# A change to a kernel

A Trainium2 kernel in raw Bass. Each change is traced through the code before it is run; then its result is given, and at the end why.

## The inputs

The reference program's inputs, by name, type and shape:

~~~text
x: float32 [8, 256, 128]
ctx_1024: float32 [8, 64, 128]
mask_1x1xSxS2_fk1: float32 [1, 1, 256, 64]
mask_BxSxS2_bk1: bool [8, 256, 64]
L0_xattn_wq: float32 [128, 128]
L0_xattn_bq: float32 [128]
L0_xattn_wk: float32 [128, 128]
L0_xattn_bk: float32 [128]
L0_xattn_wv: float32 [128, 128]
L0_xattn_bv: float32 [128]
L0_xattn_wo: float32 [128, 128]
L0_xattn_bo: float32 [128]
L0_ffn_n1_w: float32 [128]
L0_ffn_n2_w: float32 [128]
L0_ffn_wq: float32 [128, 128]
L0_ffn_wk: float32 [128, 128]
L0_ffn_wv: float32 [128, 128]
L0_ffn_wo: float32 [128, 128]
L0_ffn_qn_w: float32 [8]
L0_ffn_kn_w: float32 [8]
L0_ffn_gate_w: float32 [4, 128]
L0_ffn_e0_up: float32 [256, 128]
L0_ffn_e0_down: float32 [128, 256]
L0_ffn_e1_w1: float32 [256, 128]
L0_ffn_e1_w2: float32 [256, 128]
L0_ffn_e1_down: float32 [128, 256]
L0_ffn_e2_l1: float32 [256, 128]
L0_ffn_e2_l2: float32 [256, 256]
L0_ffn_e2_l3: float32 [256, 256]
L0_ffn_e2_l4: float32 [128, 256]
L0_ffn_e3_down: float32 [128, 128]
L0_ffn_e3_up: float32 [256, 128]
L0_ffn_e3_out: float32 [128, 256]
L1_xattn_wq: float32 [16, 128, 64]
L1_xattn_bq: float32 [16, 64]
L1_xattn_wk: float32 [16, 128, 64]
L1_xattn_bk: float32 [16, 64]
L1_xattn_wv: float32 [16, 128, 64]
L1_xattn_bv: float32 [16, 64]
L1_xattn_wo: float32 [1024, 128]
L1_xattn_bo: float32 [128]
L1_ffn_gate_w: float32 [128, 8]
L1_ffn_w1: float32 [8, 128, 512]
L1_ffn_w3: float32 [8, 128, 512]
L1_ffn_w2: float32 [8, 512, 128]
L2_xattn_Wq: float32 [128, 128]
L2_xattn_bq: float32 [128]
L2_xattn_Wk: float32 [128, 128]
L2_xattn_bk: float32 [128]
L2_xattn_Wv: float32 [128, 128]
L2_xattn_bv: float32 [128]
L2_xattn_Wo: float32 [128, 128]
L2_xattn_bo: float32 [128]
L2_ffn_Wg: float32 [8, 128]
L2_ffn_W1: float32 [8, 256, 128]
L2_ffn_W2: float32 [8, 256, 128]
L2_ffn_W3: float32 [8, 128, 256]
L3_xattn_w_cq: float32 [128]
L3_xattn_b_cq: float32 []
L3_xattn_w_c: float32 [128]
L3_xattn_b_c: float32 []
L3_xattn_w_q: float32 [128]
L3_xattn_b_q: float32 []
L3_xattn_W_l: float32 [128, 512]
L3_xattn_b_l: float32 [128]
L3_ffn_gate_w: float32 [64, 128]
L3_ffn_gate_bias: float32 [64]
L3_ffn_eg_w: float32 [64, 64, 128]
L3_ffn_eu_w: float32 [64, 64, 128]
L3_ffn_ed_w: float32 [64, 128, 64]
L3_ffn_sg_w: float32 [128, 128]
L3_ffn_su_w: float32 [128, 128]
L3_ffn_sd_w: float32 [128, 128]
~~~

## The kernel

This version passes the check below. Parts that the changes do not touch are left out, as marked.

~~~python
from contextlib import ExitStack
import concourse.bass as bass
from concourse import mybir
F32 = mybir.dt.float32
F32R = mybir.dt.float32r
BF16 = mybir.dt.bfloat16
U8 = mybir.dt.uint8
ALU = mybir.AluOpType
ACT = mybir.ActivationFunctionType
X = mybir.AxisListType.X
P = 128
B, S, D = 8, 256, 128
KEYS = 64
TILES = B * S // P
TPB = S // P
HEADS = 16
HD = D // HEADS
GROUP = 4
GROUPS = TILES // GROUP
BIG = 1.0e30
EPS_LN, EPS_RMS = 1.0e-5, 1.1920929e-07
KEEP = 32
def wait(eng, sem, value):
    if not isinstance(value, int) or value > 0:
        eng.wait_ge(sem, value)
def ds(i, n):
    return bass.ds(i * n, n)
# ... lines 28 to 30 left out
    def sb(self, name, shape, dt=F32):
        return self.stack.enter_context(self.nc.sbuf_tensor(self.tag + name, shape, dt))
    def ps(self, name, cols=512):
        return self.stack.enter_context(self.nc.psum_tensor(self.tag + name, [P, cols], F32))
    def sem(self, name):
        handle = self.stack.enter_context(self.nc.semaphore(self.tag + name))
        if self.tag:
            SPENT.append(handle.num)
        return handle
# ... lines 40 to 52 left out
def normalise(nc, tag, src, ident, root, out_T, center=True, second=None, out_natural=None, channel_scale=1.0,
# ... lines 54 to 56 left out
    with ExitStack() as stack:
# ... lines 58 to 65 left out
        ps_t = [m.ps(f"ps_t{i}") for i in range(2)]
        E = gate_w.shape[1] if gate_w is not None else 0
# ... lines 68 to 198 left out
HG = 4
ROWS = 3 * HG * HD
SUBSETS = HEADS // HG
PAIR = TPB * P
NA = 8 * HD + 8
def keep_busy(nc, bank, ones, times):
    for _ in range(times):
# ... lines 206 to 226 left out
        for row, part in ((0, 0), (32, 0 if out is self.q else 1), (64, 1 if out is self.q else 0)):
# ... lines 228 to 234 left out
def open_small(nc, tag, x, ident, root, zT, w, st, ctx2T, groupmask, takes, loads=None, arrived=None, ident_loaded=None,
               first=None):
# ... lines 237 to 244 left out
        ps_t = [m.ps(f"ps_t{i}") for i in range(2)]
# ... lines 246 to 254 left out
        cols = lambda g: slice(g * 512, (g + 1) * 512)
# ... lines 256 to 447 left out
def attend_small(nc, tag, x, w, st, ident, ident_r, groupmask, scale, ones_b, mask=None, loads=None):
    RING = 3
# ... lines 450 to 452 left out
        mx = [m.sb(f"mx{i}", [P, TPB, HEADS]) for i in range(2)]
# ... lines 454 to 457 left out
        ps_s = [m.ps(f"ps_s{i}") for i in range(2)]
        ps_t = [m.ps(f"ps_t{i}") for i in range(RING)]
        ps_o = m.ps("ps_o")
# ... lines 461 to 467 left out
        cols = lambda b: slice(b * PAIR, (b + 1) * PAIR)
# ... lines 469 to 536 left out
            def project(n):
                pe.wait_ge(onT_ready, n + 1)
                nc.tensor.matmul(ps_w[:, 0:P], onT[n % 2][:, :], w["wo"][:, :], start=True, stop=True)\
                    .then_inc(w_done, 1)
# ... lines 541 to 643 left out
            def add(n):
                dve.wait_ge(w_done, n + 1)
                dve.wait_ge(bias_added, n + 1)
                nc.vector.tensor_tensor(x[:, n, :], x[:, n, :], ps_w[:, 0:P], ALU.add).then_inc(x_done, 1)
# ... lines 648 to 686 left out
def attend_wide(nc, tag, x, w, zT, kT_all, vT_all, ident, neg, ident_b, loads=None):
    scale = 0.125
    with ExitStack() as stack:
# ... lines 690 to 695 left out
        mx = [m.sb(f"mx{i}", [P, HEADS]) for i in range(2)]
        den = [m.sb(f"den{i}", [P, HEADS]) for i in range(2)]
        pT = [m.sb(f"pT{i}", [P, 8, P]) for i in range(2)]
        ps_q = m.ps("ps_q", 1024)
        ps_s = m.ps("ps_s", 1024)
        ps_t = m.ps("ps_t", 1024)
        ps_v = m.ps("ps_v", 512)
        ps_o = m.ps("ps_o", 512)
# ... lines 704 to 809 left out
        def _(dve):
            def step(t, r, b):
# ... lines 812 to 833 left out
                if live(t, 4):
                    dve.wait_ge(o_done, t - 3)
                    dve.wait_ge(bias_added, t - 3)
                    row = x[:, bass.ds(t - 4, 1), :].rearrange("p a b -> p (a b)")
                    nc.vector.tensor_tensor(row, row, ps_o[:, 0:D], ALU.add).then_inc(x_done, 1)
            rotate(dve, step)
def project_self(nc, tag, w, zT, ident, q_all, k_all, v_all, eps_tile):
    HALF = TILES // 2
    with ExitStack() as stack:
# ... lines 843 to 848 left out
        ps_t = {n: [m.ps(f"ps_{n}{i}") for i in range(2)] for n in "qk"}
# ... lines 850 to 854 left out
        flat = lambda half: ms[:, half.start:half.stop, :].rearrange("p a b -> p (a b)")
# ... lines 856 to 858 left out
        def _(pe):
            def project(t):
                if t >= 2:
                    pe.wait_ge(ms_ready, t - 1)
                nc.tensor.matmul(ps_p[t % 2][:, 0:3 * D], zT[:, t * P:(t + 1) * P], w["wqkv"][:, :],
                                 start=True, stop=True).then_inc(p_done, 1)
# ... lines 865 to 882 left out
        def _(act):
# ... lines 884 to 893 left out
            def high(t):
# ... lines 895 to 923 left out
        def _(dve):
# ... lines 925 to 932 left out
            def low(t):
                dve.wait_ge(high_ready, t + 1)
                for n in "qk":
                    r = low_rows[n]
                    part = out_of[n][r, t, :, :].rearrange("p g c -> p (g c)")
# ... lines 938 to 949 left out
def attend_self(nc, tag, x2, w, q_all, k_all, v_all, ident, groupmask, causal, ident_b):
    scale = float(HD) ** -0.5
    NA = 8 * HD + 8
    CH = 12
    with ExitStack() as stack:
        m = Memory(nc, stack, tag)
        qs = [m.sb(f"qs{i}", [ROWS, HEADS // HG, P], F32R) for i in range(2)]
        keys = m.sb("keys", [ROWS, TPB, HEADS // HG, P])
# ... lines 958 to 960 left out
        mx = [m.sb(f"mx{i}", [P, 4]) for i in range(2)]
# ... lines 962 to 965 left out
        ps_s = [m.ps(f"ps_s{i}") for i in range(2)]
        ps_t = [m.ps(f"ps_t{i}") for i in range(2)]
        ps_o = [m.ps(f"ps_o{i}") for i in range(2)]
# ... lines 969 to 1019 left out
        def _(pool):
            def fill(b):
# ... lines 1022 to 1030 left out
                for kb in range(2):
                    out = vaug[kb][:, :, :].rearrange("p a (h c) -> p (a h) c", c=NA + HD)[:, :, 0:HD]
                    src = v_all[:, bass.ds(b * 2 + kb, 1), :].rearrange("p a (h d) -> p (a h) d", d=HD)
# ... lines 1034 to 1039 left out
        def _(pe):
            def step(n, r, b):
                if alive(n, 0):
# ... lines 1043 to 1050 left out
                    if r < 4:
                        keys = kbd[:, 4 * r:4 * r + 4, 0:P]
                        out3 = out[:, :].rearrange("p (h k) -> p h k", k=P)
                        diag, heads = out3, 4
                    else:
                        keys = kbd[:, 2 * (r - 4):2 * (r - 4) + 2, :]
# ... lines 1057 to 1094 left out
        def _(act):
            def step(n, r, b):
                if alive(n, 2):
                    act.wait_ge(t_done, n - 1)
                    wait(act, pv_done, n - 3)
                    nc.scalar.activation(pT[r % 2][:, :, :].rearrange("p a b -> p (a b)"), ps_t[r % 2][:, :],
                                         ACT.Copy).then_inc(pT_ready, 1)
                if alive(n, 0):
                    act.wait_ge(sub_done, n + 1)
                    nc.scalar.activation(sm[r % 3][:, :], sm[r % 3][:, :], ACT.Exp, scale=scale).then_inc(p_ready, 1)
                if found := finishing(TURN, r, b):
# ... lines 1106 to 1108 left out
                    nc.scalar.activation(onT[:, :], ps_w[:, 0:P], ACT.Copy).then_inc(onT_ready, 1)
            rotate_chunks(act, step, 8)
        @block.vector
        def _(dve):
# ... lines 1113 to 1115 left out
            for kb in range(2):
                ones = vaug[kb][:, :, 0:8 * (NA + 1)].rearrange("p a (h c) -> p a h c", c=NA + 1)
# ... lines 1118 to 1123 left out
            def step(n, r, b):
                if alive(n, 0):
                    heads = 4 if r < 4 else 2
                    dve.wait_ge(s_done, n + 1)
# ... lines 1128 to 1131 left out
                    nc.vector.tensor_tensor(sm[r % 3][:, :].rearrange("p (h k) -> p h k", h=heads), s3,
                                            mx[r % 2][:, 0:heads].unsqueeze(2).broadcast_to([P, heads, 512 // heads]),
                                            ALU.subtract).then_inc(sub_done, 1)
                if found := finishing(NORMALISE, r, b):
# ... lines 1136 to 1140 left out
                    dve.drain()
                    nc.vector.tensor_tensor(on[:, :].rearrange("p (a h d) -> p a h d", a=2, d=HD),
                                            halves[:, :, 0:8 * HD].rearrange("p a (h d) -> p a h d", d=HD),
                                            rden[:, :, :].unsqueeze(3).broadcast_to([P, 2, 8, HD]), ALU.mult)\
                        .then_inc(on_ready, 1)
                if found := finishing(ADD, r, b):
                    par, tile = found
                    dve.wait_ge(w_done, tile + 1)
# ... lines 1149 to 1309 stand in the diff
    rest, key = m.sb("g_rest", sh), m.sb("g_key", sh)
    mx, s1, s2 = m.sb("g_mx", [P, TILES]), m.sb("g_s1", [P, TILES]), m.sb("g_s2", [P, TILES])
    wide = lambda t: t[:, :].unsqueeze(2).broadcast_to(sh)
    ranks = rank[:, 0:E].unsqueeze(1).broadcast_to(sh)
    def first_of_max(values, out):
        nc.vector.tensor_reduce(mx[:, :], values, X, ALU.max)
        dve.drain()
        nc.vector.tensor_tensor(key[:, :, :], values, wide(mx), ALU.is_equal)
# ... lines 1318 to 1325 left out
    nc.vector.tensor_tensor(e[:, :, :], L[:, :, :], wide(mx), ALU.subtract).then_inc(dve_sem, 1)
# ... lines 1327 to 1346 left out
    last = nc.vector.tensor_tensor(G[:, :, :], sel[:, :, :], wide(s2), ALU.mult)
# ... lines 1348 to 1350 left out
class StreamedExperts:
    NAMES = ("w1", "w3", "w2")
    def __init__(self, nc, m, zero, E, NF, w1, w3, w2):
        self.nc, self.zero, self.E, self.NF, self.src = nc, zero, E, NF, (w1, w3, w2)
        slots = lambda n, dt: [m.sb(f"{n}_{i}", [P, NF * P], dt) for i in range(2)]
        self.raw = {n: slots(n, F32) for n in self.NAMES}
        self.high = {n: slots(n + "h", F32R) for n in self.NAMES}
        self.low = {n: slots(n + "l", F32R) for n in self.NAMES}
        self.loaded = [m.sem(f"w_loaded{i}") for i in range(2)]
        self.low_made = m.sem("low_made")
    def load(self, sp, p, e):
        for name, src in zip(self.NAMES, self.src):
            sp.dma_start(self.raw[name][e][:, :], src[bass.ds(p * 2 + e, 1)].rearrange("a p n -> p (a n)"))\
                .then_inc(self.loaded[e], 16)
    def split_step(self, pool, e, i):
        name = self.NAMES[i % 3]
        raw, high, low = (w[name][e][:, :] for w in (self.raw, self.high, self.low))
# ... lines 1368 to 1372 left out
        last = self.nc.gpsimd.tensor_tensor(low, raw, high, ALU.subtract)
# ... lines 1374 to 1387 left out
def experts_gated(nc, tag, x, z, L, rank, weights, ident, gates_dram, room, then_load=None):
    E, NF = weights.E, weights.NF
    U = 2 * GROUPS * NF
    K = 2 * GROUPS
    RING = 4
# ... lines 1393 to 1402 left out
    with ExitStack() as stack:
# ... lines 1404 to 1413 left out
        ps_a = [m.ps(f"ps_a{i}") for i in range(2)]
        ps_b = [m.ps(f"ps_b{i}") for i in range(2)]
        ps_y = [m.ps(f"ps_y{i}") for i in range(2)]
        ps_t = [m.ps(f"ps_t{i}") for i in range(2)]
# ... lines 1418 to 1431 left out
        def _(sp):
            def fetch_gate(p, k):
                src = gates_dram[bass.ds(p * 2 + k // GROUPS, 1), k % GROUPS * 512:(k % GROUPS + 1) * 512]
# ... lines 1435 to 1456 left out
            def add(p, k):
                pool.wait_ge(scale_done, p * K + k + 1)
                cols = slice(k % GROUPS * 512, (k % GROUPS + 1) * 512)
                nc.gpsimd.tensor_tensor(room[:, cols], room[:, cols], scaled[k % 2][:, :], ALU.add).then_inc(summed, 1)
# ... lines 1461 to 1533 left out
        def _(act):
# ... lines 1535 to 1544 left out
            def high(p, u):
# ... lines 1546 to 1598 left out
BATCH = 3
# ... lines 1600 to 1603 left out
class SortedWeights:
    RAW = 4
    def __init__(self, nc, m, NF, w1, w3, w2):
        self.nc, self.NF, self.src = nc, NF, (w1, w3, w2)
        self.F = NF * P
        self.span = 2 * self.F
        self.raw = [m.sb(f"raw{i}", [P, 3 * self.F]) for i in range(self.RAW)]
        self.high, self.low, self.down = (m.sb(n, [P, SORT_E * self.span], F32R) for n in ("high", "low", "down"))
        self.loaded = [m.sem(f"loaded{i}") for i in range(self.RAW)]
        self.high_made, self.low_made = m.sem("high_made"), m.sem("low_made")
    def load(self, sp, e):
        for i, src in enumerate(self.src):
# ... lines 1616 to 1624 left out
    def views(self, e):
        raw = self.raw[e % self.RAW]
        cols = slice(e * self.span, (e + 1) * self.span)
# ... lines 1628 to 1630 left out
    def make_high(self, act, e):
        up, down, high, _, down_high, _ = self.views(e)
        act.wait_ge(self.loaded[e % self.RAW], 48 * (e // self.RAW + 1))
        self.nc.scalar.activation(high, up, ACT.Copy)
        self.nc.scalar.activation(down_high, down, ACT.Copy).then_inc(self.high_made, 1)
    def make_low(self, dve, e):
        up, down, high, low, down_high, down_low = self.views(e)
        dve.wait_ge(self.high_made, e + 1)
        self.nc.vector.tensor_tensor(low, up, high, ALU.subtract)
        self.nc.vector.tensor_tensor(down_low, down, down_high, ALU.subtract).then_inc(self.low_made, 1)
def experts_sorted(nc, tag, x, L, rank, sort, weights, ident, rows, drams, prefilled, signals, then_load=None):
    NF, F = weights.NF, weights.F
    E = SORT_E
    CELLS = TILES * E
# ... lines 1645 to 1647 left out
    with ExitStack() as stack:
        m = Memory(nc, stack, tag)
        sh = [P, TILES, E]
        first, second, rest, key, place = (m.sb(n, sh) for n in ("first", "second", "rest", "key", "place"))
        chosen = m.sb("chosen", sh, BF16)
        mx1, mx2, top, share1, share2 = (m.sb(n, [P, TILES]) for n in ("mx1", "mx2", "top", "share1", "share2"))
# ... lines 1654 to 1667 left out
        part = [m.sb(f"part{i}", [P, D]) for i in range(2)]
# ... lines 1669 to 1683 left out
        ps_r, ps_c = ps_z[:, 0:CELLS], ps_y[:, 0:CELLS]
# ... lines 1685 to 1696 left out
        def _(sp):
# ... lines 1698 to 1707 left out
            for g in range(GROUPS):
                for k in range(PICKS):
                    first_row = k * B * S + g * GROUP * P
                    src = y_dram[first_row:first_row + GROUP * P, :].rearrange("(t p) d -> p t d", p=P)
# ... lines 1712 to 1743 left out
        def _(pe):
            pe.wait_ge(chosen_ready, 1)
            cells = chosen[:, :, :].rearrange("p t e -> p (t e)")
            nc.tensor.matmul(ps_c, sort["ones"], cells, start=True, stop=True)
            nc.tensor.matmul(ps_r, sort["upper"], cells, start=True, stop=False, skip_group_check=True)
            for t in range(1, TILES):
                last = nc.tensor.matmul(ps_r[:, t * E:], sort["ones"], cells[:, 0:CELLS - t * E], start=False,
                                        stop=t == TILES - 1, skip_group_check=True)
# ... lines 1752 to 1779 left out
            def down(j, off):
# ... lines 1781 to 1783 left out
                for f in range(NF):
                    hh, hl = (t[j % 2][:, f * P:(f + 1) * P] for t in (h_high, h_low))
                    both, one = (weights.down[:, bass.ds(off + f * 2 * D, n)] for n in (2 * D, D))
# ... lines 1787 to 1841 left out
        def _(dve):
            wide = lambda t: t[:, :].unsqueeze(2).broadcast_to(sh)
# ... lines 1844 to 1937 left out
def experts_mixed(nc, tag, x, x2, w, zT, L, rank):
    HID = ("a0", "a1", "u0", "u1", "b0", "b1", "g0", "v0", "g1", "v1", "c0", "c1", "d0", "p0", "p1")
    ORDER = HID[:13] + ("y0", "p0", "p1", "y1", "y2", "y3")
    ACT_OPS = ("a0", "a1", "u0", "u1", "b0", "b1", "g0", "g1", "c0", "c1", "d0", "p0", "p1")
    NB = 5
# ... lines 1943 to 1946 left out
    with ExitStack() as stack:
# ... lines 1948 to 1957 left out
        bank = {n: ps_h[i % NB] for i, n in enumerate(HID)}
# ... lines 1959 to 2001 left out
        def _(act):
            act.wait_ge(logits_shifted, 1)
            e_flat = gate_exp[:, :, :].rearrange("p a b -> p (a b)")
            nc.scalar.activation(e_flat, e_flat, ACT.Exp).then_inc(gates_exp, 1)
# ... lines 2006 to 2013 left out
        def _(dve):
            top2_gates(nc, m, dve, gates_exp, logits_shifted, L, gate_exp, G, 4, rank, 1.0e-8)
            def group(g):
# ... lines 2017 to 2025 left out
                for e in range(4):
                    dve.wait_ge(down_done, g * 4 + e + 1)
                    for j in range(GROUP):
                        row = x2[:, bass.ds(g * GROUP + j, 1), KEEP:D].rearrange("p a b -> p (a b)")
                        last = nc.vector.scalar_tensor_tensor(
                            out=row, in0=ps_y[e % 2][:, j * D + KEEP:(j + 1) * D],
                            scalar=G[:, bass.ds(g * GROUP + j, 1), e], in1=row, op0=ALU.mult, op1=ALU.add)
                    last.then_inc(added, 1)
                    dve.drain()
            first_then_others(dve, group)
            nc.vector.tensor_tensor(x[:, :, :], x[:, :, :], x2[:, :, :], ALU.add)
class ManyExperts:
    PIECES = 4
# ... lines 2039 to 2067 stand in the diff
    BLOCKS = (E * W) // P + 1
    SHARED = BLOCKS - 1
    PAIRS = E // 2
    SLOTS = 4
    SENTINEL = 3.0e38
    turned_gates = room[0:E, :]
    with ExitStack() as stack:
        m = Memory(nc, stack, tag)
        s = [m.sb(f"s{i}", [P, 512]) for i in range(3)]
        h = [m.sb(f"h{i}", [P, 512]) for i in range(3)]
        h_parts = [[m.sb(f"h_{part}{i}", [P, 512], F32R) for part in ("high", "low")] for i in range(3)]
        y = m.sb("y", [P, 512])
        gate = [m.sb(f"gate{i}", [P, 512]) for i in range(SLOTS)]
# ... lines 2081 to 2087 stand in the diff
        ps_b = [m.ps(f"ps_b{i}") for i in range(3)]
        ps_g = m.ps("ps_g")
        ps_y = m.ps("ps_y")
        gate_loaded = [m.sem(f"gate_loaded{i}") for i in range(SLOTS)]
        gates_stored = [m.sem(f"gates_stored{g}") for g in range(GROUPS)]
        (scores_ready, gates_ready, gates_turned, gates_out, a_done, b_done, s_ready, h_ready, g_ready, high_ready,
         low_ready, down_done, y_out, y_turned, added) = (m.sem(n) for n in (
             "scores_ready", "gates_ready", "gates_turned", "gates_out", "a_done", "b_done", "s_ready", "h_ready",
# ... lines 2096 to 2114 left out
        def _(sp):
            def fetch(g, pair):
                for e in range(2):
                    src = gates_dram[2 * pair + e:2 * pair + e + 1, ds(g, 512)].partition_broadcast(W)
                    sp.dma_start(gate[pair % SLOTS][e * W:(e + 1) * W, :], src).then_inc(gate_loaded[pair % SLOTS], 16)
            def group(g):
                for pair in range(PAIRS):
                    if pair >= SLOTS or not isinstance(g, int):
                        sp.wait_ge(g_ready, g * PAIRS + pair - SLOTS + 1)
# ... lines 2124 to 2131 left out
        def _(pe):
# ... lines 2133 to 2140 left out
            def step(n, c, g):
                if alive(n, 0):
# ... lines 2143 to 2146 left out
                    for bank, w, done in ((ps_a, weights.gate, a_done), (ps_b, weights.up, b_done)):
                        three_passes(nc, bank[c % 3][:, :], [part[:, cols] for part in w], rhs).then_inc(done, 1)
# ... lines 2149 to 2165 left out
        def _(act):
# ... lines 2167 to 2185 left out
            def high(n, c, g, lag):
# ... lines 2187 to 2206 left out
        def _(dve):
            flat = lambda a: a.rearrange("p a b -> p (a b)")
# ... lines 2209 to 2244 left out
            def step(n, c, g):
                if alive(n, 0):
                    dve.wait_ge(s_ready, n + 1)
                    dve.wait_ge(b_done, n + 1)
# ... lines 2249 to 2251 left out
                if alive(n, 1):
                    k, _ = of(c, g, 1)
                    dve.wait_ge(high_ready, n)
                    nc.vector.tensor_tensor(h_parts[k % 3][1][:, :], h[k % 3][:, :], h_parts[k % 3][0][:, :],
                                            ALU.subtract).then_inc(low_ready, 1)
# ... lines 2257 to 2264 left out
def arrive(nc, sem, value):
    with nc.Block() as block:
        @block.sync
        def _(sp):
            sp.wait_ge(sem, value)
def build(nc, A, out):
    with ExitStack() as top:
        m = Memory(nc, top)
        x = m.sb("x", [P, TILES, D])
        zT = m.sb("zT", [P, TILES * P])
        ident = m.sb("ident", [P, P])
# ... lines 2276 to 2278 left out
        until = m.sb("until", [P, SORT_E, SORT_E])
        starts = m.sb("starts", [1, BLOCKS])
        blank = m.sb("blank", [P, ROW])
        prefilled = m.sem("prefilled")
        groupmask = m.sb("groupmask", [ROWS, HG])
        ones = m.sb("ones", [1, P])
        zero = m.sb("zero", [P, 1])
# ... lines 2286 to 2292 stand in the diff
        two_way = {n: m.sb("L3" + n, sh) for n, sh in (
            ("w_cq", [P, 1]), ("w_c", [P, 1]), ("w_q", [P, 1]), ("b_cq", [P, 1]), ("b_c", [P, 1]), ("b_q", [P, 1]),
            ("wl", [P, 4, D]), ("b_l", [P, D]))}
        gate1, gate2 = m.sb("gate1", [P, 8]), m.sb("gate2", [P, 8])
        gate3 = m.sb("gate3", [P, 64])
        bias3 = m.sb("bias3", [P, 64])
        x_loaded = [m.sem(f"x_loaded{g}") for g in range(GROUPS)]
        ident_loaded, soonest_loaded, first_loaded, soon_loaded, later_loaded = (m.sem(n) for n in (
            "ident_loaded", "soonest_loaded", "first_loaded", "soon_loaded", "later_loaded"))
        stored = m.sem("stored")
        sorted_dram = [nc.dram_tensor(f"sorted{i}", (BLOCKS * P, ROW), F32).ap() for i in range(1)]
        y_dram = [nc.dram_tensor(f"sorted_y{i}", (PICKS * B * S, D), F32).ap() for i in range(1)]
        drams = list(zip(sorted_dram, y_dram))
        signals = [(m.sem(f"scattered{i}"), [m.sem(f"y_stored{i}_{r}") for r in range(4)]) for i in range(1)]
# ... lines 2307 to 2309 left out
        gates_dram = nc.dram_tensor("gates_by_expert", (64, B * S), F32).ap()
# ... lines 2311 to 2343 left out
        ctx_rows = mf.sb("ctx_rows", [P, B * KEYS // P, D])
        whole = lambda tile: tile[tuple(slice(None) for _ in tile.shape)]
        soonest = [(ctx_rows, A["ctx"].rearrange("(t p) d -> p t d", p=P)), (small0["wk"], A["L0wk"]),
                   (small0["bk"], A["L0bk"]), (small0["wq"], A["L0wq"]), (small0["bq"], A["L0bq"])]
        first = [(t, A["L0" + k]) for k, t in small0.items() if k in ("wv", "bv")]
        first += [(takes, A["takes"]), (eye2, A["eye2"]), (mask0, A["mask0"].rearrange("(t p) k -> p t k", p=P)),
                  (groupmask, A["groupmask"]), (causal, A["causal"]), (upper, A["upper"]),
# ... lines 2351 to 2357 stand in the diff
        later += [(gate2, A["gate2"]), (gate3, A["gate3"]), (bias3, A["bias3"])]
        with nc.Block() as block:
            @block.sync
            def _(sp):
                for g in range(GROUPS):
                    tiles = slice(g * GROUP, (g + 1) * GROUP)
                    sp.dma_start(x[:, tiles, :], A["x"].rearrange("(t p) d -> p t d", p=P)[:, tiles, :])\
                        .then_inc(x_loaded[g], 16)
                    if g == 0:
                        sp.dma_start(ident[:, :], A["ident"]).then_inc(ident_loaded, 16)
            @block.scalar
            def _(act):
                for tile, src in soonest:
                    act.dma_start(tile[tuple(slice(None) for _ in tile.shape)], src).then_inc(soonest_loaded, 16)
# ... lines 2372 to 2381 left out
        def load(tiles, loaded, blanks=()):
            def program(sp):
                for tile, src in tiles:
                    sp.dma_start(whole(tile), src).then_inc(loaded, 16)
                for dram in blanks:
                    sp.dma_start(dram.rearrange("(b p) c -> p b c", p=P),
                                 blank[:, :].unsqueeze(1).broadcast_to([P, BLOCKS, ROW])).then_inc(prefilled, 16)
            return program
        idn = ident[:, :]
# ... lines 2391 to 2440 left out
        with ExitStack() as stack:
            mw = Memory(nc, stack, "w1_")
            weights = SortedWeights(nc, mw, 4, A["L1w1"], A["L1w3"], A["L1w2"])
# ... lines 2444 to 2455 left out
        many = ManyExperts(nc, m, 66 * 64, A["L3eg"], A["L3eu"], A["L3ed"])
        with ExitStack() as stack:
            mw = Memory(nc, stack, "w2_")
            weights = StreamedExperts(nc, mw, zero[:, 0:1], 8, 2, A["L2w1"], A["L2w3"], A["L2w2"])
            z = [mw.sb(n, [P, TILES * P], F32R) for n in ("z_high", "z_low")]
            normalise(nc, "n7_", x, idn, root_ln, zT, gate_w=gate2, logits=logits[8], then=ACT.Exp, parts=z,
                      loads=weights.first_loads, meanwhile=weights.first_splits)
            experts_gated(nc, "e2_", x, z, logits[8], rank, weights, idn, gates_dram, zT,
                          lambda sp: many.load_piece(sp, 0))
# ... lines 2465 to 2471 stand in the diff
        experts_many(nc, "e3_", x, z, logits[64], bias3[:, :], many, idn,
                     gates_dram, zT)
        finish()
def lay_out(i):
    import numpy as np
    c = lambda a: np.ascontiguousarray(a)
    rows = lambda v: c(np.broadcast_to(v.reshape(1, -1), (P, v.size)))
# ... lines 2479 to 2541 left out
~~~

## The check

Each version is built for the chip and then run in the instruction-level simulator with its race detector on. The run must end, and the outputs must be finite and agree with the reference within bounds. A version can fail by a data race, a semaphore race, a deadlock, NaN or inf, wrong values, a read of memory that it has not written, or a refusal by the build. The simulator fills memory that was never written with NaN and refuses most reads of bytes that still belong to an earlier tile.

## Change 1, to the kernel above

~~~diff
--- before.py
+++ after.py
@@ -1149,161 +1149,205 @@
                     row = x2[:, bass.ds(tile, 1), KEEP:D].rearrange("p a b -> p (a b)")
                     nc.vector.tensor_tensor(row, row, ps_w[:, P + KEEP:2 * P], ALU.add).then_inc(x_done, 1)
             rotate_chunks(dve, step, 8)
-def attend_two_way(nc, tag, x, w, zT, ctxT, ctx_nat, ident, ones, many):
+def attend_two_way(nc, tag, x, w, zT, ctxT, ctx2, ident, many):
+    PAIRS = B // 2
+    W = 2 * S
     with ExitStack() as stack:
         m = Memory(nc, stack, tag)
-        R = m.sb("R", [P, B * KEYS + KEYS])
-        qrow = m.sb("qrow", [P, B * KEYS])
+        many.second_room(m)
+        R = m.sb("R", [P, B * KEYS])
         wq_bc = m.sb("wq_bc", [P, P])
         const = m.sb("const", [P, 1])
-        NS = 4
-        seqs = range(NS)
-        a = [m.sb(f"a{i}", [P, TPB, KEYS]) for i in seqs]
-        mx = [m.sb(f"mx{i}", [P, TPB]) for i in seqs]
-        rs = [m.sb(f"rs{i}", [P, TPB]) for i in seqs]
-        aT = [m.sb(f"aT{i}", [KEYS, S]) for i in seqs]
-        row = [m.sb(f"row{i}", [1, S]) for i in seqs]
-        one = [m.sb(f"one{i}", [1, 2]) for i in seqs]
-        c2q = [m.sb(f"c2q{i}", [P, S]) for i in seqs]
-        prod = [m.sb(f"prod{i}", [P, S]) for i in seqs]
-        tmp = [m.sb(f"tmp{i}", [P, S]) for i in seqs]
-        q2c = [m.sb(f"q2c{i}", [P, 1]) for i in seqs]
-        w14 = [m.sb(f"w14{i}", [P, D]) for i in seqs]
-        ps_s = [m.ps(f"ps_s{i}") for i in seqs]
-        ps_a = [m.ps(f"ps_a{i}") for i in seqs]
-        ps_c, ps_q = ps_a, ps_s[NS - 1]
-        (wq_ready, qrow_done, set_up, s_done, sub_done, exp_done, a_ready, a_turned, aT_ready,
-         row_sub, row_exp, row_ready, c_done, c2q_ready, ready, o_done, x_done, bias_added) = (m.sem(n) for n in (
-             "wq_ready", "qrow_done", "set_up", "s_done", "sub_done", "exp_done", "a_ready",
-             "a_turned", "aT_ready", "row_sub", "row_exp", "row_ready", "c_done", "c2q_ready", "ready",
-             "o_done", "x_done", "bias_added"))
+        pick = m.sb("pick", [B, B, P])
+        a = m.sb("a", [P, TILES, KEYS])
+        mx, mxc, rs = (m.sb(n, [P, TILES]) for n in ("mx", "mxc", "rs"))
+        aT = m.sb("aT", [P, B * P])
+        row = m.sb("row", [B, S])
+        top, total = m.sb("top", [B, 1]), m.sb("total", [B, 1])
+        tmp = m.sb("tmp", [P, W])
+        q2c = m.sb("q2c", [P, 2])
+        w14 = [m.sb(f"w14{i}", [P, 2, D]) for i in range(2)]
+        prod = [m.sb(f"prod{i}", [P, W]) for i in range(2)]
+        c2q = [m.sb(f"c2q{i}", [P, W]) for i in range(2)]
+        ps_s = [m.ps(f"ps_s{i}") for i in range(2)]
+        ps_t = [m.ps(f"ps_t{i}") for i in range(2)]
+        ps_x, ps_b, ps_c, ps_o = (m.ps(n) for n in ("ps_x", "ps_b", "ps_c", "ps_o"))
+        spread_in, turned_in, out_in = (ps_b, ps_s[0]), ((ps_c, ps_s[1]), (ps_x, ps_t[1])), (ps_o, ps_t[0])
+        (wq_ready, set_up, pick_ready, s_done, mx_ready, sub_done, exp_done, a_ready, a_turned, aT_ready, mx_turned,
+         row_sub, row_exp, row_ready, b_done, w14_ready, c_done, c2q_ready, prod_ready, o_done, x_done, bias_added) = (
+             m.sem(n) for n in (
+                 "wq_ready", "set_up", "pick_ready", "s_done", "mx_ready", "sub_done", "exp_done", "a_ready", "a_turned",
+                 "aT_ready", "mx_turned", "row_sub", "row_exp", "row_ready", "b_done", "w14_ready", "c_done",
+                 "c2q_ready", "prod_ready", "o_done", "x_done", "bias_added"))
         block = stack.enter_context(nc.Block())
+        half_tiles = lambda h: slice(h * TILES // 2, (h + 1) * TILES // 2)
+        pair_cols = lambda p: slice(p * W, (p + 1) * W)
+        by_tile = lambda cols, j: cols.rearrange("p (i j c) -> p i j c", j=TPB, c=P)[:, :, j, :]
+        one_tile = lambda bank: bank[:, 0:2 * P].rearrange("p (i c) -> p i c", c=P)
         block.sync(many.loads)
         @block.gpsimd
         def _(pool):
-            for i in range(B // NS):
-                for t in range(i * NS * TPB, (i + 1) * NS * TPB):
-                    last = nc.gpsimd.tensor_tensor(x[:, t, :], x[:, t, :], w["b_l"][:, :], ALU.add)
-                last.then_inc(bias_added, 1)
-                for piece in (2 * i, 2 * i + 1):
-                    many.make_low(pool, piece)
+            many.make_low(pool, 0)
+            for t in range(TILES):
+                nc.gpsimd.tensor_tensor(x[:, t, :], x[:, t, :], w["b_l"][:, :], ALU.add).then_inc(bias_added, 1)
+            for piece in range(1, many.PIECES):
+                many.make_low(pool, piece)
         @block.tensor
         def _(pe):
             pe.wait_ge(wq_ready, 1)
-            nc.tensor.matmul(ps_q[:, :], wq_bc[:, :], ctxT[:, :], start=True, stop=True).then_inc(qrow_done, 1)
+            for h in range(2):
+                keys = ctxT[:, h * B * KEYS // 2:(h + 1) * B * KEYS // 2].rearrange("p (b k) -> p b k", k=KEYS)
+                nc.tensor.matmul(ps_s[h][:, :].rearrange("p (b j k) -> p b j k", j=TPB, k=KEYS), wq_bc[:, :],
+                                 keys.unsqueeze(2).broadcast_to([P, B // 2, TPB, KEYS]), start=True, stop=False,
+                                 skip_group_check=True)
             pe.wait_ge(set_up, 1)
-            for i in range(B // NS):
-                for r in seqs:
-                    wait(pe, x_done, (i - 1) * NS + r + 1)
+            for h in range(2):
+                for i in range(TILES // 2):
+                    t = h * TILES // 2 + i
+                    b = t // TPB
+                    last = nc.tensor.matmul(ps_s[h][:, i * KEYS:(i + 1) * KEYS], zT[:, t * P:(t + 1) * P],
+                                            R[:, b * KEYS:(b + 1) * KEYS], start=False, stop=True, skip_group_check=True)
+                last.then_inc(s_done, 1)
+            pe.wait_ge(mx_ready, 2)
+            for j in range(TPB):
+                last = nc.tensor.transpose(ps_x[0:B, j * P:(j + 1) * P],
+                                           mxc[:, :].rearrange("p (b j) -> p j b", j=TPB)[:, j, :], ident)
+            last.then_inc(mx_turned, 1)
+            for h in range(2):
+                pe.wait_ge(a_ready, h + 1)
+                for i in range(B // 2):
+                    b = h * B // 2 + i
+                    last = nc.tensor.transpose(ps_t[h][:, i * P:(i + 1) * P],
+                                               a[:, TPB * b:TPB * b + TPB, :].rearrange("p j k -> p (j k)"), ident)
+                last.then_inc(a_turned, 1)
+            def spread_rows(p):
+                wait(pe, w14_ready, p - 1)
+                for i in range(2):
+                    last = nc.tensor.matmul(spread_in[p % 2][:, i * S:(i + 1) * S], pick[:, 2 * p + i, :], row[:, :],
+                                            start=True, stop=True)
+                last.then_inc(b_done, 1)
+            def mix_keys(p):
+                pe.wait_ge(aT_ready, p // 2 + 1)
+                wait(pe, c2q_ready, p - 1)
+                wait(pe, prod_ready, p - 1)
+                for i in range(2):
+                    b = 2 * p + i
                     for j in range(TPB):
-                        last = nc.tensor.matmul(ps_s[r][:, j * P:(j + 1) * P], zT[:, (i * NS + r) * S + j * P:(i * NS + r) * S + (j + 1) * P],
-                                                R[:, bass.ds((i * NS + r) * KEYS, 2 * KEYS)], start=True, stop=True)
-                    last.then_inc(s_done, 1)
-                for r in seqs:
-                    pe.wait_ge(a_ready, i * NS + r + 1)
-                    for j in range(TPB):
-                        nc.tensor.transpose(ps_a[r][0:1, S + j * P:S + (j + 1) * P], mx[r][:, j:j + 1], ident)
-                    for j in range(TPB):
-                        last = nc.tensor.transpose(ps_a[r][0:KEYS, j * P:(j + 1) * P], a[r][:, j, :], ident)
-                    last.then_inc(a_turned, 1)
-                for r in seqs:
-                    pe.wait_ge(aT_ready, i * NS + r + 1)
-                    pe.wait_ge(row_sub, i * NS + r + 1)
-                    nc.tensor.matmul(ps_c[r][:, 0:S], ctx_nat[:, i * NS + r, :], aT[r][:, :], start=True, stop=True)
-                    pe.wait_ge(row_ready, i * NS + r + 1)
-                    nc.tensor.matmul(ps_c[r][:, S:2 * S], ones, row[r][:, :], start=True, stop=True)\
-                        .then_inc(c_done, 1)
-                for r in seqs:
-                    pe.wait_ge(ready, i * NS + r + 1)
-                    for j in range(TPB):
-                        cols = slice(j * P, (j + 1) * P)
-                        out = ps_s[r][:, S + j * P:S + (j + 1) * P]
-                        nc.tensor.matmul(out, zT[:, (i * NS + r) * S + j * P:(i * NS + r) * S + (j + 1) * P], w14[r][:, :], start=True, stop=False)
-                        nc.tensor.matmul(out, c2q[r][:, cols], w["wl"][:, 1, :], start=False, stop=False)
-                        last = nc.tensor.matmul(out, prod[r][:, cols], w["wl"][:, 2, :], start=False, stop=True)
-                    last.then_inc(o_done, 1)
+                        half = slice(j * KEYS, (j + 1) * KEYS)
+                        last = nc.tensor.matmul(turned_in[p % 2][j][:, i * P:(i + 1) * P], ctx2[half, b, :],
+                                                aT[half, b * P:(b + 1) * P], start=True, stop=True)
+                last.then_inc(c_done, 1)
+            def project(p):
+                wait(pe, x_done, p - 1)
+                pe.wait_ge(c2q_ready, p + 1)
+                pe.wait_ge(w14_ready, p + 1)
+                pe.wait_ge(prod_ready, p + 1)
+                for i in range(2 * TPB):
+                    out, cols = out_in[p % 2][:, i * D:(i + 1) * D], slice(i * P, (i + 1) * P)
+                    t = 2 * TPB * p + i
+                    nc.tensor.matmul(out, zT[:, t * P:(t + 1) * P], w14[p % 2][:, i // TPB, :], start=True, stop=False)
+                    nc.tensor.matmul(out, c2q[p % 2][:, cols], w["wl"][:, 1, :], start=False, stop=False)
+                    last = nc.tensor.matmul(out, prod[p % 2][:, cols], w["wl"][:, 2, :], start=False, stop=True)
+                last.then_inc(o_done, 1)
+            pe.wait_ge(pick_ready, 1)
+            pe.wait_ge(row_ready, 1)
+            for p in range(PAIRS + 1):
+                if p < PAIRS:
+                    spread_rows(p)
+                    mix_keys(p)
+                if p > 0:
+                    project(p - 1)
         @block.scalar
         def _(act):
-            for i in range(B // NS):
-                for r in seqs:
-                    act.wait_ge(sub_done, i * NS + r + 1)
-                    flat = a[r][:, :, :].rearrange("p a b -> p (a b)")
-                    nc.scalar.activation(flat, flat, ACT.Exp).then_inc(exp_done, 1)
-                for r in seqs:
-                    act.wait_ge(a_turned, i * NS + r + 1)
-                    nc.scalar.activation(aT[r][:, :], ps_a[r][0:KEYS, 0:S], ACT.Copy).then_inc(aT_ready, 1)
-                    act.wait_ge(row_sub, i * NS + r + 1)
-                    nc.scalar.activation(row[r][:, :], row[r][:, :], ACT.Exp).then_inc(row_exp, 1)
-                many.make_high(act, 2 * i + 1)
-                for r in seqs:
-                    act.wait_ge(c_done, i * NS + r + 1)
-                    nc.scalar.activation(c2q[r][:, :], ps_c[r][:, 0:S], ACT.Copy).then_inc(c2q_ready, 1)
-                if i < B // NS - 1:
-                    many.make_high(act, 2 * i + 2)
+            nc.scalar.activation(pick[:, :, :], ident[0:B, 0:B].unsqueeze(2).broadcast_to([B, B, P]), ACT.Copy)\
+                .then_inc(pick_ready, 1)
+            for h in range(2):
+                act.wait_ge(sub_done, h + 1)
+                flat = a[:, half_tiles(h), :].rearrange("p t k -> p (t k)")
+                nc.scalar.activation(flat, flat, ACT.Exp).then_inc(exp_done, 1)
+            act.wait_ge(row_sub, 1)
+            nc.scalar.activation(row[:, :], row[:, :], ACT.Exp).then_inc(row_exp, 1)
+            for h in range(2):
+                act.wait_ge(a_turned, h + 1)
+                nc.scalar.activation(aT[:, h * B * P // 2:(h + 1) * B * P // 2], ps_t[h][:, :], ACT.Copy)\
+                    .then_inc(aT_ready, 1)
+            def turned_keys(p):
+                act.wait_ge(c_done, p + 1)
+                wait(act, o_done, p - 1)
+                for j in range(TPB):
+                    last = nc.scalar.activation(by_tile(c2q[p % 2][:, :], j), one_tile(turned_in[p % 2][j]), ACT.Copy)
+                last.then_inc(c2q_ready, 1)
+            many.make_high(act, 1)
+            for p in range(PAIRS):
+                turned_keys(p)
+                if p == 1:
+                    many.make_high(act, 2)
+            many.make_high(act, 3)
         @block.vector
         def _(dve):
-            nc.vector.tensor_copy(wq_bc[:, :], w["w_q"][:, 0:1].broadcast_to([P, P]))
-            nc.vector.tensor_tensor(const[:, :], w["b_q"][:, 0:1], w["b_c"][:, 0:1], ALU.add).then_inc(wq_ready, 1)
-            nc.vector.tensor_scalar(R[:, 0:B * KEYS], ctxT[:, :], w["w_cq"][:, 0:1], w["w_c"][:, 0:1],
-                                    ALU.mult, ALU.add)
-            nc.vector.memset(R[:, B * KEYS:], 0.0)
+            nc.vector.tensor_copy(wq_bc[:, :], w["w_q"][:, 0:1].broadcast_to([P, P])).then_inc(wq_ready, 1)
+            nc.vector.tensor_tensor(const[:, :], w["b_q"][:, 0:1], w["b_c"][:, 0:1], ALU.add)
+            nc.vector.tensor_scalar(R[:, :], ctxT[:, :], w["w_cq"][:, 0:1], w["w_c"][:, 0:1], ALU.mult, ALU.add)\
+                .then_inc(set_up, 1)
             dve.drain()
             nc.vector.tensor_tensor(const[:, :], const[:, :], w["b_cq"][:, 0:1], ALU.add)
+            wide = lambda tile, h: tile[:, half_tiles(h)].unsqueeze(2).broadcast_to([P, TILES // 2, KEYS])
+            for h in range(2):
+                dve.wait_ge(s_done, h + 1)
+                scores = ps_s[h][:, :].rearrange("p (t k) -> p t k", k=KEYS)
+                nc.vector.tensor_reduce(mx[:, half_tiles(h)], scores, X, ALU.max)
+                dve.drain()
+                nc.vector.tensor_scalar(mxc[:, half_tiles(h)], mx[:, half_tiles(h)], const[:, 0:1], None, ALU.add)\
+                    .then_inc(mx_ready, 1)
+                dve.drain()
+                nc.vector.scalar_tensor_tensor(out=a[:, half_tiles(h), :], in0=scores, scalar=const[:, 0:1],
+                                               in1=wide(mxc, h), op0=ALU.add, op1=ALU.subtract).then_inc(sub_done, 1)
+            def normalise_keys(h):
+                dve.wait_ge(exp_done, h + 1)
+                nc.vector.reduce_sum(rs[:, half_tiles(h)], a[:, half_tiles(h), :], X)
+                dve.drain()
+                nc.vector.reciprocal(rs[:, half_tiles(h)], rs[:, half_tiles(h)])
+                dve.drain()
+                nc.vector.tensor_tensor(a[:, half_tiles(h), :], a[:, half_tiles(h), :], wide(rs, h), ALU.mult)\
+                    .then_inc(a_ready, 1)
+            dve.wait_ge(mx_turned, 1)
+            nc.vector.tensor_reduce(top[:, :], ps_x[0:B, 0:S], X, ALU.max)
             dve.drain()
-            dve.wait_ge(qrow_done, 1)
-            nc.vector.tensor_scalar(qrow[:, :], ps_q[:, :], const[:, 0:1], None, ALU.add).then_inc(set_up, 1)
+            nc.vector.tensor_scalar(row[:, :], ps_x[0:B, 0:S], top[:, 0:1], None, ALU.subtract).then_inc(row_sub, 1)
+            normalise_keys(0)
+            dve.wait_ge(row_exp, 1)
+            nc.vector.reduce_sum(total[:, :], row[:, :], X)
             dve.drain()
-            for i in range(B // NS):
-                for r in seqs:
-                    dve.wait_ge(s_done, i * NS + r + 1)
-                    nc.vector.tensor_tensor(a[r][:, :, :],
-                                            ps_s[r][:, 0:S].rearrange("p (j k) -> p j k", k=P)[:, :, 0:KEYS],
-                                            qrow[:, ds(i * NS + r, KEYS)].unsqueeze(1).broadcast_to([P, TPB, KEYS]),
-                                            ALU.add)
-                    dve.drain()
-                    nc.vector.tensor_reduce(mx[r][:, :], a[r][:, :, :], X, ALU.max)
-                    dve.drain()
-                    nc.vector.tensor_tensor(a[r][:, :, :], a[r][:, :, :],
-                                            mx[r][:, :].unsqueeze(2).broadcast_to([P, TPB, KEYS]), ALU.subtract)\
-                        .then_inc(sub_done, 1)
-                for r in seqs:
-                    dve.wait_ge(exp_done, i * NS + r + 1)
-                    nc.vector.reduce_sum(rs[r][:, :], a[r][:, :, :], X)
-                    dve.drain()
-                    nc.vector.reciprocal(rs[r][:, :], rs[r][:, :])
-                    dve.drain()
-                    nc.vector.tensor_tensor(a[r][:, :, :], a[r][:, :, :],
-                                            rs[r][:, :].unsqueeze(2).broadcast_to([P, TPB, KEYS]), ALU.mult)\
-                        .then_inc(a_ready, 1)
-                for r in seqs:
-                    dve.wait_ge(aT_ready, i * NS + r + 1)
-                    nc.vector.tensor_reduce(one[r][:, 0:1], ps_a[r][0:1, S:2 * S], X, ALU.max)
-                    dve.drain()
-                    nc.vector.tensor_scalar(row[r][:, :], ps_a[r][0:1, S:2 * S], one[r][:, 0:1], None, ALU.subtract)\
-                        .then_inc(row_sub, 1)
-                for r in seqs:
-                    dve.wait_ge(row_exp, i * NS + r + 1)
-                    nc.vector.reduce_sum(one[r][:, 1:2], row[r][:, :], X)
-                    dve.drain()
-                    nc.vector.reciprocal(one[r][:, 1:2], one[r][:, 1:2])
-                    dve.drain()
-                    nc.vector.tensor_scalar(row[r][:, :], row[r][:, :], one[r][:, 1:2], None, ALU.mult)\
-                        .then_inc(row_ready, 1)
-                for r in seqs:
-                    dve.wait_ge(c2q_ready, i * NS + r + 1)
-                    nc.vector.tensor_tensor(tmp[r][:, :], zT[:, ds(i * NS + r, S)], ps_c[r][:, S:2 * S], ALU.mult)
-                    dve.drain()
-                    nc.vector.reduce_sum(q2c[r][:, :], tmp[r][:, :], X)
-                    dve.drain()
-                    nc.vector.scalar_tensor_tensor(out=w14[r][:, :], in0=w["wl"][:, 3, :], scalar=q2c[r][:, 0:1],
-                                                   in1=w["wl"][:, 0, :], op0=ALU.mult, op1=ALU.add)
-                    nc.vector.tensor_tensor(prod[r][:, :], zT[:, ds(i * NS + r, S)], c2q[r][:, :], ALU.mult).then_inc(ready, 1)
-                dve.wait_ge(bias_added, i + 1)
-                for r in seqs:
-                    dve.wait_ge(o_done, i * NS + r + 1)
-                    xs = x[:, bass.ds((i * NS + r) * TPB, TPB), :]
-                    nc.vector.tensor_tensor(xs, xs, ps_s[r][:, S:2 * S].rearrange("p (j d) -> p j d", d=D), ALU.add)\
-                        .then_inc(x_done, 1)
+            nc.vector.reciprocal(total[:, :], total[:, :])
+            dve.drain()
+            nc.vector.tensor_scalar(row[:, :], row[:, :], total[:, 0:1], None, ALU.mult).then_inc(row_ready, 1)
+            normalise_keys(1)
+            def add(p):
+                dve.wait_ge(o_done, p + 1)
+                dve.wait_ge(bias_added, 2 * TPB * (p + 1))
+                xs = x[:, 2 * TPB * p:2 * TPB * (p + 1), :]
+                nc.vector.tensor_tensor(xs, xs, out_in[p % 2][:, :].rearrange("p (t d) -> p t d", d=D), ALU.add)\
+                    .then_inc(x_done, 1)
+            for p in range(PAIRS):
+                dve.wait_ge(b_done, p + 1)
+                nc.vector.tensor_tensor(tmp[:, :], zT[:, pair_cols(p)], spread_in[p % 2][:, :], ALU.mult)
+                dve.drain()
+                nc.vector.reduce_sum(q2c[:, :], tmp[:, :].rearrange("p (b s) -> p b s", s=S), X)
+                dve.drain()
+                wait(dve, o_done, p - 1)
+                for i in range(2):
+                    last = nc.vector.scalar_tensor_tensor(out=w14[p % 2][:, i, :], in0=w["wl"][:, 3, :],
+                                                          scalar=q2c[:, i:i + 1], in1=w["wl"][:, 0, :],
+                                                          op0=ALU.mult, op1=ALU.add)
+                last.then_inc(w14_ready, 1)
+                dve.wait_ge(c_done, p + 1)
+                for j in range(TPB):
+                    last = nc.vector.tensor_tensor(by_tile(prod[p % 2][:, :], j), by_tile(zT[:, pair_cols(p)], j),
+                                                   one_tile(turned_in[p % 2][j]), ALU.mult)
+                last.then_inc(prod_ready, 1)
+                if p > 0:
+                    add(p - 1)
+            add(PAIRS - 1)
 def top2_gates(nc, m, dve, act_sem, dve_sem, L, e, G, E, rank, eps, done=None):
     sh = [P, TILES, E]
     sel, pick = m.sb("g_sel", sh), m.sb("g_pick", sh)
@@ -2039,29 +2083,36 @@
     def __init__(self, nc, m, cols, eg, eu, ed):
         self.nc, self.src = nc, (eg, eu, ed)
         self.piece = cols // self.PIECES
-        self.raw = [m.sb(n + "_raw", [P, self.piece]) for n in ("eg", "eu", "ed")]
-        self.loaded, self.high_made, self.low_made = (m.sem(n) for n in ("loaded", "high_made", "low_made"))
+        self.raw = [[m.sb(n + "_raw", [P, self.piece]) for n in ("eg", "eu", "ed")]]
+        self.loaded = [m.sem(f"loaded{i}") for i in range(2)]
+        self.high_made, self.low_made = m.sem("high_made"), m.sem("low_made")
     def make_room(self, m):
         self.gate, self.up, self.down = self.parts = [
             [m.sb(n + part, [P, self.piece * self.PIECES], F32R) for part in ("_high", "_low")]
             for n in ("eg", "eu", "ed")]
+    def second_room(self, m):
+        self.raw.append([m.sb(n + "_raw", [P, self.piece]) for n in ("eg", "eu", "ed")])
     def load_piece(self, sp, i):
-        for raw, src in zip(self.raw, self.src):
-            sp.dma_start(raw[:, :], src[:, bass.ds(i * self.piece, self.piece)]).then_inc(self.loaded, 16)
+        for raw, src in zip(self.raw[i % 2], self.src):
+            sp.dma_start(raw[:, :], src[:, bass.ds(i * self.piece, self.piece)]).then_inc(self.loaded[i % 2], 16)
     def loads(self, sp):
-        for i in range(1, self.PIECES):
-            sp.wait_ge(self.low_made, i)
+        self.load_piece(sp, 1)
+        for i in range(2, self.PIECES):
+            sp.wait_ge(self.low_made, i - 1)
             self.load_piece(sp, i)
     def make_high(self, act, i):
-        act.wait_ge(self.loaded, i * 48 + 48)
-        for raw, (high, _) in zip(self.raw, self.parts):
+        act.wait_ge(self.loaded[i % 2], 48 * (i // 2 + 1))
+        for raw, (high, _) in zip(self.raw[i % 2], self.parts):
             last = self.nc.scalar.activation(high[:, bass.ds(i * self.piece, self.piece)], raw[:, :], ACT.Copy)
         last.then_inc(self.high_made, 1)
     def make_low(self, pool, i):
         pool.wait_ge(self.high_made, i + 1)
-        for raw, (high, low) in zip(self.raw, self.parts):
-            cols = bass.ds(i * self.piece, self.piece)
-            last = self.nc.gpsimd.tensor_tensor(low[:, cols], raw[:, :], high[:, cols], ALU.subtract)
+        part = self.piece // 3
+        for raw, (high, low) in zip(self.raw[i % 2], self.parts):
+            for k in range(3):
+                cols = bass.ds(i * self.piece + k * part, part)
+                last = self.nc.gpsimd.tensor_tensor(low[:, cols], raw[:, k * part:(k + 1) * part], high[:, cols],
+                                                    ALU.subtract)
         last.then_inc(self.low_made, 1)
 def experts_many(nc, tag, x, z, L, bias, weights, ident, gates_dram, room):
     E, W, GRP = 64, 64, 8
@@ -2081,7 +2132,7 @@
         G = m.sb("G", [P, TILES, E])
         grp = m.sb("grp", [P, TILES, 12])
         grp_rest = m.sb("grp_rest", [P, TILES, 12])
-        cand, rest = (raw[:, 0:TILES * (E + 2)].rearrange("p (t e) -> p t e", e=E + 2) for raw in weights.raw[0:2])
+        cand, rest = (raw[:, 0:TILES * (E + 2)].rearrange("p (t e) -> p t e", e=E + 2) for raw in weights.raw[0][0:2])
         top = m.sb("top", [P, TILES, 8])
         den = m.sb("den", [P, TILES])
         ps_a = [m.ps(f"ps_a{i}") for i in range(3)]
@@ -2286,7 +2337,7 @@
         eps = m.sb("eps", [P, 3])
         logits = {E: m.sb(f"logits{E}", [P, TILES, E]) for E in (4, 8)}
         ctxT = m.sb("ctxT", [P, B * KEYS])
-        ctx_nat = m.sb("ctx_nat", [KEYS, B, D])
+        ctx_nat = m.sb("ctx_nat", [P, B, D])
         small2 = {n: m.sb("L2" + n, sh) for n, sh in (
             ("wq", [P, D]), ("wk", [P, D]), ("wv", [P, D]), ("wo", [P, D]), ("bq", [P, 1]), ("bk", [P, 1]),
             ("bv", [P, D]), ("bo", [P, D]))}
@@ -2351,7 +2402,7 @@
                   (mask1, A["mask1"].rearrange("(t p) k -> p t k", p=P)), (small0["wo"], A["L0wo"]),
                   (small0["bo"], A["L0bo"])]
         soon = [(rank, A["rank"]), (until, A["until"].rearrange("p (a b) -> p a b", b=SORT_E)), (starts, A["starts"]),
-                (ctx_nat, A["ctx"].rearrange("(b k) d -> k b d", k=KEYS))]
+                *((ctx_nat[half * KEYS:(half + 1) * KEYS, :, :], A["ctx"].rearrange("(b k) d -> k b d", k=KEYS)) for half in range(2))]
         soon += [(t, A["L0f" + k]) for k, t in self_w.items()] + [(t, A["L1" + k]) for k, t in wide1.items()]
         soon += [(gate1, A["gate1"])]
         later = [(t, A["L2" + k]) for k, t in small2.items()] + [(t, A["L3" + k]) for k, t in two_way.items()]
@@ -2465,7 +2516,7 @@
         clear_spent(nc)
         many.make_room(m)
         normalise(nc, "n8_", x, idn, root_ln, zT, then=ACT.Exp, before=lambda act: many.make_high(act, 0))
-        attend_two_way(nc, "t3_", x, two_way, zT, ctxT, ctx_nat, idn, ones[:, :], many)
+        attend_two_way(nc, "t3_", x, two_way, zT, ctxT, ctx_nat, idn, many)
         z = [m.sb(n, [P, TILES * P], F32R) for n in ("z_high", "z_low")]
         logits[64] = m.sb("logits64", [P, TILES, 64])
         normalise(nc, "n9_", x, idn, root_ln, zT, gate_w=gate3, logits=logits[64], then=ACT.Sigmoid, parts=z)
~~~

### Trace

1. The diff, in order.
 - `attend_two_way` is rewritten. Work runs over four pairs of batches (`W = 512`). SBUF tiles are `R`, `wq_bc`, `const`, `pick`, `a`, `mx`, `mxc`, `rs`, `aT`, `row`, `top`, `total`, `tmp`, `q2c`, and two each of `w14`, `prod`, `c2q`. PSUM is `ps_s[0..1]`, `ps_t[0..1]`, `ps_x`, `ps_b`, `ps_c`, `ps_o`, later reused through `spread_in`, `turned_in`, `out_in`. There are 22 semaphores.
 - `ManyExperts` gets two raw slots, `loaded[0..1]`, `second_room`, and `make_low` in thirds.
 - `experts_many` takes `cand` and `rest` from `weights.raw[0]`.
 - `ctx_nat` grows to `[P, B, D]` and is loaded by two DMAs, one per partition half.
 - The call passes no `ones`.

2. PSUM count. `ps_s` 2, `ps_t` 2 and four singles make 8 banks, which is exactly what there is. Every `ps` is `[P, 512]` fp32, one bank. Closed.

3. Scores. For h=0, `keys` is `[P, 4, 2, 64]` by broadcast, 512 columns, and the matmul into `ps_s[0]` has `start=True`. The eight matmuls with `start=False` then add `zT` times `R` into columns `i*64`. Does anything clear the bits in between? The only start matmul between them goes to `ps_s[1]`, another bank. `R` is waited for by `set_up`. Closed: the sum is zT·R plus the query row.

4. Vector front part. `const` gets its second add after `dve.drain()`, and its first reader follows another drain. `mxc = mx + const`, and `a = scores + const - mxc`, written after a drain. The scalar_tensor_tensor has one PSUM tensor input and one SBUF input, so it keeps within the limit of one PSUM tensor input. `mx_ready` reaches 2, then PE transposes `mxc` columns b*2+j into `ps_x[0:8, j*128:]`. `row` becomes `[8, 256]`, one batch per partition. Closed.

5. Is there a cycle in the front part? ACT waits `sub_done` 1, 2, then `row_sub` 1, then `a_turned` 1, 2. DVE gives both `sub_done`, waits `mx_turned`, gives `row_sub`, waits `exp_done` 1, gives `a_ready` 1, waits `row_exp`, gives `row_ready`, then waits `exp_done` 2 and gives `a_ready` 2. PE gives `mx_turned` before it waits on `a_ready`. Each wait is met by an earlier item of another queue. No cycle.

6. Turning `a`. For h, PE transposes four `[128, 128]` blocks into `ps_t[h]`, columns `i*P`, and increments `a_turned`. ACT copies all 512 columns with `nc.scalar.activation(aT[:, h * B * P // 2:...], ps_t[h][:, :], ACT.Copy)` and increments `aT_ready`. So `aT_ready` 1 says `ps_t[0]` is read, and only `aT_ready` 2 says `ps_t[1]` is read.

7. PE main loop, p=0. `pick_ready` 1 is ACT's first instruction; `row_ready` 1 comes from DVE before `a_ready` 2. `spread_rows(0)` skips its wait (value -1) and writes `ps_b`. `mix_keys(0)` waits `aT_ready` 1, skips the other two, and writes `turned_in[0] = (ps_c, ps_s[1])`. Is `ps_s[1]` still being read? DVE read it before `sub_done` 2, and PE has already passed `a_ready` 2, which DVE gives later. Closed. The two row halves (j=0 on partitions 0..63, j=1 on 64..127) go to different banks, so these two row tiles need no wait between them.

8. PE main loop, p=1. `spread_rows(1)` waits value 0, which `wait` skips, and writes `ps_s[0]`, long since read by DVE. `mix_keys(1)`: `pe.wait_ge(aT_ready, p // 2 + 1)` is 1//2+1 = 1, already met at p=0. `wait(pe, c2q_ready, 0)` and `wait(pe, prod_ready, 0)` emit nothing. It writes `turned_in[1] = (ps_x, ps_t[1])`.
 - `ps_x`: its last readers on DVE precede `row_ready`. Closed.
 - `ps_t[1]`: does something order this write after ACT's copy of `ps_t[1]` into the second half of `aT`? That copy increments `aT_ready` to 2. PE has waited only for `pick_ready` 1 and `aT_ready` 1 from ACT, both incremented before the copy completes. `project(0)`, which waits `c2q_ready` 1 and would imply the copy, is issued after `mix_keys(1)` in the loop (`spread_rows(p)`, `mix_keys(p)`, then `project(p - 1)`).
 - Waits on DVE: `row_ready` 1 and `a_ready` 2 both precede `a_turned` 2, so they say nothing of the copy either.
 
 Nothing orders the two. PE overwrites `ps_t[1][:, 0:256]`, columns that hold the transposed weights of batches 4 and 5, while ACT may still be reading the whole bank.

9. Timing of step 8. After `a_turned` 2 ACT starts a 512-column copy, possibly behind the h=0 copy. PE meanwhile has two `spread` matmuls, four `mix` matmuls, two more `spread` matmuls and the first `mix` of p=1. The order thus rests on durations alone. The Trainium skill's PSUM page also says that a TensorE write and a ScalarE read in one bank and quadrant at once collide and return wrong data.

10. Shared reads. ACT's `turned_keys(p)` and DVE's `prod` product both wait `c_done` p+1 and then read the same two banks in the same order j=0, 1. Does a semaphore separate them? `prod` waits only `b_done`, `o_done` and `c_done`; `turned_keys` waits only `c_done` and `o_done`. Neither waits for the other. That same PSUM page counts read against read of two engines among the collisions, so this is a second possible bank conflict; whether the check's detector reports read pairs is not settled by the printed code.

11. Later trips. p=2: `spread_rows` waits `w14_ready` 1 for `ps_b`; `mix_keys` waits `aT_ready` 2, `c2q_ready` 1, `prod_ready` 1 for `ps_c` and `ps_s[1]`. p=3 waits `c2q_ready` 2 and `prod_ready` 2 for `ps_x` and `ps_t[1]`. `project(1)` writes `ps_t[0]`, read by ACT before `aT_ready` 1. `project(2)` waits `x_done` 1 for `ps_o`. `w14[0]` at p=2 waits `o_done` 1. For PE's bank writes the steady state closes; of these, only the first use of `ps_t[1]` is short of a wait.

12. Streamed weights. Piece is 66*64/4 = 1056, thirds of 352. Piece 1 goes to `raw[1]`, piece 2 to `raw[0]` after `low_made` 1, piece 3 to `raw[1]` after `low_made` 2. `make_high` waits 48, 96 and 96 for pieces 1, 2, 3. The next DMAs on each `loaded` semaphore start only after the previous 48 was consumed. No semaphore race. `cand` uses `raw[0]`, which outlives the stack.

13. `ctx_nat` rows 64..127 are written by the second DMA on the same list, under the same name, and `ctx2[half, b, :]` starts at partition 64 with `aT[half]`, also 64. SBUF grows by roughly 11.5 KiB in this stage, but the total rests on omitted allocations.

14. Weighing. The missing order on `ps_t[1]` between ACT's second `aT` copy and `mix_keys(1)` holds on every schedule, as no chain of waits exists. The joint ACT and DVE reads are a second hazard of the same kind. No deadlock or refusal shows in the printed lines. The forecast is a data race, on PSUM bank `ps_t[1]`.

Verdict before the run: it fails with a data race (chance of passing: 6 in 100).

### Result

The version failed with a data race.

~~~text
PsumBankConflict: PSUM bank conflict (core 0): PE WRITE(t3_ps_t1) and the earlier Activation READ(t3_ps_t1) both use PSUM bank 3, partitions 0-31, and nothing orders them: the earlier instruction is Activation instruction #944 and engine PE is only synchronized with Activation instructions through #943.
Prior Instruction I-12251 : ACT Activation wait:S[t3_a_turned]>=2 out=[dt.float32@t3_aT_set+512:[[1024, 128], [1, 512]]] in=[dt.float32@t3_ps_t1_set:[[512, 128], [1, 512]], 0, 1, 0] func=ActivationFunctionType.Copy  update:S[t3_aT_ready]++1
Current Instruction I-12154 :  PE Matmult out=[dt.float32@t3_ps_t1_set:[[512, 128], [1, 128]]] in=[dt.float32@t3_aT_set+65792:[[1024, 64], [1, 128]], dt.float32@ctx_nat_set+65792:[[1024, 64], [1, 128]]] start_tensor_calc=True stop_tensor_calc=True tile_size=(64, 128) tile_position=(64, 0) 
~~~

## Trying a fix

Step 8 found it: `mix_keys(1)` waits `aT_ready` 1, while Activation #944 reads `t3_ps_t1` and makes count 2; PE knows #943. Pair 1 needs count 2. Step 10's unordered bank reads need `c2q_ready` before DVE's product.

~~~diff
--- before.py
+++ after.py
@@ -1228,5 +1228,5 @@
                 last.then_inc(b_done, 1)
             def mix_keys(p):
-                pe.wait_ge(aT_ready, p // 2 + 1)
+                pe.wait_ge(aT_ready, min(p + 1, 2))
                 wait(pe, c2q_ready, p - 1)
                 wait(pe, prod_ready, p - 1)
@@ -1342,4 +1342,5 @@
                 last.then_inc(w14_ready, 1)
                 dve.wait_ge(c_done, p + 1)
+                dve.wait_ge(c2q_ready, p + 1)
                 for j in range(TPB):
                     last = nc.vector.tensor_tensor(by_tile(prod[p % 2][:, :], j), by_tile(zT[:, pair_cols(p)], j),
~~~

PE now waits for `aT_ready` 1, 2, 2, 2, so the write to `ps_t[1]` follows ACT's second copy. DVE reads each `turned_in` bank only after ACT has finished. No cycle arises: `turned_keys(p)` needs `c_done` p+1 and `o_done` p-1, both already waited for by DVE, and `make_high` 1 and 2 depend only on DMAs and Pool's piece 0. No memory is added. Left-out lines or a hidden wrong value remain the risk. Chance of passing: 85 in 100.

The patched version passed the check.

The pass confirms that both waits build without a deadlock and that the reported conflict is gone; the patched version was not run on a chip. The patch cures the fault by ordering the bank's reuse. `dve.wait_ge(c2q_ready, p + 1)` gives up the overlap of ACT's and DVE's bank reads. It is coarser than needed, since DVE could read bank j=0 while ACT reads j=1. No run tested that hunk alone.

## Why change 1 failed

A wait that guards the data a matmul reads need not guard the bank that it writes. `p // 2 + 1` counts the half of `aT` that is read, and the other half's copy still holds the bank. In the first kernel `ps_c` was `ps_a`, and `pe.wait_ge(aT_ready, i * NS + r + 1)` counted ACT's read of that very bank; `row_sub` counted DVE's. The Trainium skill's PSUM page makes an actual overlap of a TensorE write and a ScalarE read in one bank and quadrant a hardware error with wrong data. On a chip, the missing order allows it; no run on a chip is shown.

The trace in hindsight. Step 8 decided it, with the exact bank, copy and missing wait. Step 13's "roughly 11.5 KiB" should be 11,488 bytes, about 11.2 KiB (41,044 against 29,556 bytes per partition). Step 10's second hazard, ACT and DVE both reading the `turned_in` banks, is not settled by either run: the message names only the first, and the patched version orders both. The failing run does settle that the build got through its SBUF allocation, which step 13 left open.

To carry over. When a PSUM bank is reused, check that each reuse, the first included, is ordered after the earlier accesses of the other engines, by a wait of its own or through a chain of waits. The wait on the data that the matmul reads may supply that order, but it does not have to.
